# A change to a kernel

A Trainium2 kernel in raw Bass. Each change is traced through the code before it is run; then its result is given, and at the end why.

## The inputs

From the reference program:

~~~python
kernel_name = 'mk_adaln_d2_jaxref_r8_f3b2fb'
~~~

The reference program's inputs, by name, type and shape:

~~~text
L0_attn_x: float32 [2, 1024, 128]
L0_attn_WQ: float32 [128, 128]
L0_attn_WK: float32 [128, 128]
L0_attn_WV: float32 [128, 128]
L0_attn_WO: float32 [128, 128]
L0_ffn_gate_w: float32 [64, 128]
L0_ffn_gate_bias: float32 [64]
L0_ffn_eg_w: float32 [64, 64, 128]
L0_ffn_eu_w: float32 [64, 64, 128]
L0_ffn_ed_w: float32 [64, 128, 64]
L0_ffn_sg_w: float32 [128, 128]
L0_ffn_su_w: float32 [128, 128]
L0_ffn_sd_w: float32 [128, 128]
L0_c: float32 [2, 128]
L0_wmod: float32 [128, 768]
L1_attn_ln0_w: float32 [128]
L1_attn_ln0_b: float32 [128]
L1_attn_ln1_w: float32 [4, 128]
L1_attn_ln1_b: float32 [4, 128]
L1_attn_ln2_w: float32 [4, 128]
L1_attn_ln2_b: float32 [4, 128]
L1_attn_time_decay: float32 [4, 128]
L1_attn_time_first: float32 [4, 128]
L1_attn_tmk: float32 [4, 128]
L1_attn_tmv: float32 [4, 128]
L1_attn_tmr: float32 [4, 128]
L1_attn_Wk: float32 [4, 128, 128]
L1_attn_Wv: float32 [4, 128, 128]
L1_attn_Wr: float32 [4, 128, 128]
L1_attn_Wo: float32 [4, 128, 128]
L1_attn_cmk: float32 [4, 128]
L1_attn_cmr: float32 [4, 128]
L1_attn_Wck: float32 [4, 512, 128]
L1_attn_Wcv: float32 [4, 128, 512]
L1_attn_Wcr: float32 [4, 128, 128]
L1_ffn_gate_w: float32 [128, 8]
L1_ffn_w1: float32 [8, 128, 64]
L1_ffn_w2: float32 [8, 64, 128]
L1_ffn_w3: float32 [8, 128, 64]
L1_c: float32 [2, 128]
L1_wmod: float32 [128, 768]
~~~

## The kernel

This version passes the check below. Parts that the changes do not touch are left out, as marked.

~~~python
import math
from contextlib import ExitStack
import concourse.bass as bass
from concourse import mybir
ALU = mybir.AluOpType
ACT = mybir.ActivationFunctionType
F32 = mybir.dt.float32
BF16 = mybir.dt.bfloat16
AX_X = mybir.AxisListType.X
P = 128
B = 2
S = 1024
# ... lines 13 to 15 left out
NC = T // CH
# ... lines 17 to 32 left out
    def sem(self, name):
        return self.nc.alloc_semaphore(name)
class LnSems:
    def __init__(self, mem):
        self.centred = mem.sem("ln_centred")
        self.squared = mem.sem("ln_squared")
        self.variance = mem.sem("ln_variance")
        self.logged = mem.sem("ln_logged")
        self.rstd = mem.sem("ln_rstd")
        self.scaled = mem.sem("ln_scaled")
def chunk(c, n=CH):
    return slice(c * n, (c + 1) * n)
# ... lines 45 to 47 left out
def ln_centre(pe, G, n, src, par=None):
    par = n % 2 if par is None else par
    if not isinstance(n, int) or n >= 2:
        pe.wait_ge(G.ln.scaled, n - 1)
    pe.matmul(G.bank[par][:, :], G.centre[:, :], src, start=True, stop=True).then_inc(G.ln.centred, 1)
def ln_variance(pe, G, n, par=None):
    par = n % 2 if par is None else par
    pe.wait_ge(G.ln.squared, n + 1)
    if not isinstance(n, int) or n >= 2:
        pe.wait_ge(G.ln.rstd, n - 1)
    pe.matmul(G.bank[2 + par][:, :], G.mean[:, :], G.sq[:, par, :], start=True, stop=True)\
        .then_inc(G.ln.variance, 1)
def ln_square(act, G, n, par=None):
    par = n % 2 if par is None else par
    act.wait_ge(G.ln.centred, n + 1)
    if not isinstance(n, int) or n >= 2:
        act.wait_ge(G.ln.variance, n - 1)
    act.activation(G.sq[:, par, :], G.bank[par][:, :], ACT.Square).then_inc(G.ln.squared, 1)
def ln_rstd(act, G, n, par=None):
    par = n % 2 if par is None else par
    act.wait_ge(G.ln.variance, n + 1)
    if not isinstance(n, int) or n >= 2:
        act.wait_ge(G.ln.scaled, n - 1)
    act.activation(G.rs[:, par, :], G.bank[2 + par][:, :], ACT.Ln, bias=G.eps[:, 0:1])\
        .then_inc(G.ln.logged, 1)
    act.wait_ge(G.ln.logged, n + 1)
    act.activation(G.rs[:, par, :], G.rs[:, par, :], ACT.Exp, scale=-0.5).then_inc(G.ln.rstd, 1)
def ln_scale(dve, G, n, dst, w, par=None):
    par = n % 2 if par is None else par
    dve.wait_ge(G.ln.rstd, n + 1)
    dve.scalar_tensor_tensor(dst, G.bank[par][:, :], w, G.rs[:, par, :], ALU.mult, ALU.mult)\
        .then_inc(G.ln.scaled, 1)
class Global:
    pass
def stage_setup(nc, G, A):
    mem = G.mem
    with ExitStack() as ctx:
# ... lines 85 to 104 left out
        with nc.Block() as block:
# ... lines 106 to 121 left out
            def _(act):
# ... lines 123 to 133 left out
                for c in range(2):
                    ln_square(act, G, c)
# ... lines 136 to 164 left out
            def _(dve):
# ... lines 166 to 169 left out
                dve.tensor_scalar(G.centre[:, :], G.ident[:, :], -1.0 / P, None, ALU.add).then_inc(centre_done, 1)
# ... lines 171 to 190 left out
                dve.tensor_scalar(G.decay[:, :], G.decay[:, :], -1.0, None, ALU.mult).then_inc(w_kept, 1)
                dve.wait_ge(mod_psum, 1)
                dve.tensor_copy(G.mod[:, :, :, :],
                                G.bank[7][:, 0:24].rearrange("p (l j b) -> p l j b", l=2, j=6)).then_inc(mod_step, 1)
                dve.wait_ge(mod_step, 1)
                gates = G.mod[:, :, 2:6:3, :]
                ones = G.mod[:, :, 1:5:3, :]
                dve.tensor_scalar(sign[:, :, :, :], gates, 0.0, 2.0, ALU.is_ge, ALU.mult).then_inc(mod_step, 1)
                for l in range(2):
                    dve.scalar_tensor_tensor(mag[:, l], gates[:, l], -1.0, gates[:, l], ALU.mult, ALU.max)\
                        .then_inc(mod_step, 1)
                dve.tensor_scalar(ones, ones, 1.0, None, ALU.add).then_inc(mod_step, 1)
# ... lines 203 to 205 left out
                for l in range(2):
                    dve.scalar_tensor_tensor(gates[:, l], sign[:, l], -1.0, mag[:, l], ALU.add, ALU.mult)\
                        .then_inc(mod_done, 1)
            @block.tensor
            def _(pe):
# ... lines 211 to 227 left out
                for c in range(2):
                    ln_centre(pe, G, c, G.x[:, chunk(c)])
                for c in range(2):
                    ln_variance(pe, G, c)
# ... lines 232 to 241 left out
def stage_qkv(nc, G):
    mem = G.mem
    with ExitStack() as ctx:
# ... lines 245 to 248 left out
        h_done = mem.sem("h_done")
# ... lines 250 to 253 left out
        sa, ca = G.mod[:, 0, 0, :], G.mod[:, 0, 1, :]
        with nc.Block() as block:
            @block.tensor
            def _(pe):
                def project(c):
                    pe.wait_ge(h_done, c + 1)
# ... lines 260 to 270 left out
                for c in range(1, NC):
                    if c + 1 < NC:
                        ln_centre(pe, G, c + 1, G.x[:, chunk(c + 1)])
                    if c >= 2:
                        ln_variance(pe, G, c)
# ... lines 276 to 278 left out
            def _(act):
# ... lines 280 to 291 left out
                for c in range(1, NC):
                    if c + 1 < NC:
                        ln_square(act, G, c + 1)
# ... lines 295 to 299 left out
            def _(dve):
# ... lines 301 to 315 left out
                for c in range(NC):
                    b = c // 2
                    ln_scale(dve, G, c, h[:, chunk(c)], ca[:, b:b + 1])
                    dve.wait_ge(G.ln.scaled, c + 1)
                    dve.tensor_scalar(h[:, chunk(c)], h[:, chunk(c)], sa[:, b:b + 1], None, ALU.add)\
                        .then_inc(h_done, 1)
# ... lines 322 to 342 left out
                    sp.wait_ge(parts_out[1][par], 48)
                sp.wait_ge(G.ones_done, 1)
                load_group(sp, G, 0)
                store(2)
                store(3)
def load_group(sp, G, g):
    heads, tokens = bass.ds(HG * (g % 4), HG), bass.ds((g // 4) * S, S)
    for r in range(3):
        sp.dma_start(G.qa[3 * DK * r:3 * DK * (r + 1), g % RING, :, :], G.rows_d[0][:, heads, tokens])\
            .then_inc(G.qk_in, 16)
    sp.dma_start(G.ka[0:ROWS, g % RING, :, :], G.rows_d[1][:, heads, tokens]).then_inc(G.qk_in, 16)
def stage_attention(nc, G):
    mem = G.mem
    SCALE = 1.0 / math.sqrt(DK)
    PIECES = [(h, i, k0, min(CH, (i + 1) * P - k0), i if k0 == 0 else 4 + i)
              for h in range(HG) for i in range(8) for k0 in range(0, (i + 1) * P, CH)]
    NP = len(PIECES)
    UNITS = [(c, j, p) for c in range(2) for j in range(4 * c + 4) for p in range(2)]
    NU = len(UNITS)
# ... lines 362 to 368 stand in the diff
    assert at == NP
    TURN = next(u for u in range(NU) if SCHED[u][0].stop == NP) + 1
    PV_C0 = 9
    DEN_C0, OUT_C0 = PV_C0 + 2, PV_C0 + 5
    PROJECT = 8
    TAIL_DEN = 2
    with ExitStack() as ctx:
        m = Memory(nc, ctx)
        qa, ka, qk_in = G.qa, G.ka, G.qk_in
        va_g = [m.sb(f"va_g{i}", [P, 8, HG, 32]) for i in range(2)]
        pt = m.sb("pt", [P, 4, 2, CH])
        part_max = m.sb("part_max", [P, HG, 12])
        top = m.sb("top", [P, HG, 8])
        neg = m.sb("neg", [P, 3, HG, 8], BF16)
        neg_rest = m.sb("neg_rest", [P, 2, HG, 8])
        neg_t = m.sb("neg_t", [3 * HG * 8, P], BF16)
        acc = m.sb("acc", [P, 2, CH])
        rden = m.sb("rden", [P, 2, CH])
        v_in = mem.sem("v_in")
# ... lines 388 to 405 left out
        with nc.Block() as block:
# ... lines 407 to 445 left out
            def _(pe):
                def pieces(g, which):
                    for n in which:
                        h, i, k0, nk, _ = PIECES[n]
                        if not isinstance(g, int) or NP * g + n >= 2:
                            pe.wait_ge(piece_max, NP * g + n - 1)
# ... lines 452 to 523 left out
                pieces(0, range(NP))
# ... lines 525 to 555 left out
            def _(dve):
                def pieces(g, which):
                    for n in which:
                        h, i, k0, nk, slot = PIECES[n]
                        dve.wait_ge(piece_psum, NP * g + n + 1)
                        dve.tensor_reduce(part_max[:, h, slot:slot + 1], max_bank[n % 2][:, 0:nk], AX_X, ALU.max)\
                            .then_inc(piece_max, 1)
                def negate(g):
                    dve.wait_ge(piece_max, NP * (g + 1))
# ... lines 565 to 567 left out
                    dve.tensor_scalar(neg[:, 0, :, :], part_max[:, :, 0:8], -1.0, None, ALU.mult).then_inc(max_step, 1)
                    dve.wait_ge(max_step, 6 * g + 2)
                    dve.scalar_tensor_tensor(neg_rest[:, 0, :, :], part_max[:, :, 0:8], -1.0, neg[:, 0, :, :],
                                             ALU.mult, ALU.subtract).then_inc(max_step, 1)
# ... lines 572 to 586 left out
                def normalise(g, c):
                    dve.wait_ge(den_inv, 2 * g + c + 1)
                    dve.tensor_tensor(G.o[:, g % 4, bass.ds((g // 4) * S + c * CH, CH)], acc[:, c, :], rden[:, c, :],
                                      ALU.mult).then_inc(out_done, 1)
# ... lines 591 to 609 left out
                pieces(0, range(NP))
# ... lines 611 to 619 left out
def add_attention(dve, G, c):
    dve.wait_ge(G.wo_psum, c + 1)
    dve.scalar_tensor_tensor(G.x[:, chunk(c)], G.bank[5 if c == 1 else 4][:, :], G.mod[:, 0, 2, c // 2:c // 2 + 1],
                             G.x[:, chunk(c)], ALU.mult, ALU.add).then_inc(G.x_new, 1)
BIG = 3e38
def stage_router(nc, G, A):
    mem = G.mem
    E, GROUPS, KEEP_GROUPS, TOP = 64, 8, 4, 6
    PER = E // GROUPS
    with ExitStack() as ctx:
# ... lines 630 to 643 left out
        x_new, h_done = G.x_new, mem.sem("h2_done")
# ... lines 645 to 648 left out
        cb, sb_ = G.mod[:, 0, 4, :], G.mod[:, 0, 3, :]
        n0 = G.ln_count
        G.ln_count += NC
        with nc.Block() as block:
            @block.tensor
            def _(pe):
                def logits(c):
                    pe.wait_ge(h_done, c + 1)
                    if c >= 1:
                        pe.wait_ge(exp_done, c)
                    for t in range(4):
                        mm = pe.matmul(G.bank[5][:, chunk(t, E)], G.h[:, chunk(4 * c + t, P)], G.gate0[:, :],
                                       start=True, stop=True)
                    mm.then_inc(logit_psum, 1)
# ... lines 663 to 669 left out
                def norm(c):
                    pe.wait_ge(x_new, c + 1)
                    ln_centre(pe, G, n0 + c, G.x[:, chunk(c)])
                    ln_variance(pe, G, n0 + c)
                norm(0)
                norm(1)
                logits(0)
                project(pe, G, 2)
                logits(1)
                for c in range(2, NC):
                    norm(c)
                    if c + 1 < NC:
                        pe.wait_ge(x_new, c + 1)
                        project(pe, G, c + 1)
                    logits(c)
# ... lines 685 to 688 left out
            def _(act):
# ... lines 690 to 699 left out
                for c in range(2):
                    ln_square(act, G, n0 + c)
                    ln_rstd(act, G, n0 + c)
                exponentials(0)
                exponentials(1)
                for c in range(2, NC):
                    ln_square(act, G, n0 + c)
                    ln_rstd(act, G, n0 + c)
# ... lines 708 to 712 left out
            def _(dve):
# ... lines 714 to 718 left out
                def route(c):
                    t4 = slice(4 * c, 4 * c + 4)
                    sc = score[:, t4, :]
                    dve.wait_ge(exp_done, c + 1)
                    link(dve.tensor_scalar(sc, sc, 1.0, None, ALU.add))
                    link(dve.reciprocal(sc, sc))
                    link(dve.tensor_tensor(sc, sc, G.gate_bias[:, :].unsqueeze(1).to_broadcast([P, 4, E]), ALU.add))
# ... lines 726 to 734 left out
                    for t in range(4 * c, 4 * c + 4):
                        last = dve.tensor_tensor(wide[:, t, 0:E].rearrange("p (g e) -> p g e", g=GROUPS),
                                                 score[:, t, :].rearrange("p (g e) -> p g e", g=GROUPS),
                                                 gmask[:, t, :].unsqueeze(2).to_broadcast([P, GROUPS, PER]), ALU.mult)
# ... lines 739 to 743 left out
                    link(dve.tensor_reduce(total[:, t4, 0], best6[:, t4, 0:TOP], AX_X, ALU.add))
                    link(dve.tensor_scalar(total[:, t4, :], total[:, t4, :], 1e-8, None, ALU.add))
# ... lines 746 to 750 left out
                    link(dve.tensor_tensor(chosen[:, t4, :], chosen[:, t4, :], wide[:, t4, 0:E], ALU.mult))
                    dve.tensor_tensor(chosen[:, t4, :], chosen[:, t4, :], total[:, t4, :].to_broadcast([P, 4, E]),
                                      ALU.mult).then_inc(comb_done, 1)
# ... lines 754 to 757 left out
                def norm(c):
                    ln_scale(dve, G, n0 + c, G.h[:, chunk(c)], cb[:, c // 2:c // 2 + 1])
                    dve.wait_ge(G.ln.scaled, n0 + c + 1)
                    dve.tensor_scalar(G.h[:, chunk(c)], G.h[:, chunk(c)], sb_[:, c // 2:c // 2 + 1], None, ALU.add)\
                        .then_inc(h_done, 1)
                norm(0)
                norm(1)
                for c in range(NC):
# ... lines 766 to 768 left out
                    if c + 2 < NC:
                        norm(c + 2)
# ... lines 771 to 787 left out
def stage_experts(nc, G, A):
    mem = G.mem
    STEPS = 33
    with ExitStack() as ctx:
# ... lines 792 to 812 left out
        with nc.Block() as block:
# ... lines 814 to 887 left out
            def _(dve):
                def step(s, k, last=False):
                    for c in range(NC):
# ... lines 891 to 893 left out
                        dve.tensor_tensor(gu[:, c % 2, :], sg[:, c % 2, :], u_bank[:, :], ALU.mult).then_inc(gu_done, 1)
# ... lines 895 to 901 left out
                        else:
                            dve.tensor_tensor(hid[:, c, :], gu[:, c % 2, :], comb[k][:, chunk(c)], ALU.mult).then_inc(hid_done, 1)
                steps(dve, step)
                for c in range(NC):
                    dve.wait_ge(y_psum, 4 * (STEPS - 1) + c + 1)
                    dve.scalar_tensor_tensor(G.x[:, chunk(c)], y_bank[c][:, :], G.mod[:, 0, 5, c // 2:c // 2 + 1],
                                             G.x[:, chunk(c)], ALU.mult, ALU.add).then_inc(G.x_l0, 1)
# ... lines 909 to 917 left out
def stage_rwkv_in(nc, G, A):
    mem = G.mem
    with ExitStack() as ctx:
        m = Memory(nc, ctx)
        h = m.sb("h_mod", [P, T])
        h_done = mem.sem("h3_done")
        n0 = G.ln_count
        G.ln_count += 2 * NC
        ca, sa = G.mod[:, 1, 1, :], G.mod[:, 1, 0, :]
        w, b = G.vec[:, 44:45], G.vec[:, 45:46]
        CALLS = [(0, 0), (0, 1), (0, 2), (1, 0), (0, 3), (1, 1), (1, 2), (1, 3)]
        with nc.Block() as block:
# ... lines 930 to 934 left out
            def _(pe):
                for n, (which, c) in enumerate(CALLS):
                    if n >= 2:
                        ln_variance(pe, G, n0 + n - 1)
                    if which == 1:
                        pe.wait_ge(h_done, c + 1)
                    ln_centre(pe, G, n0 + n, (h if which else G.x)[:, chunk(c)])
                    if n == 1:
                        ln_variance(pe, G, n0)
                ln_variance(pe, G, n0 + 7)
            @block.scalar
            def _(act):
                for n in range(len(CALLS)):
                    if n >= 2:
                        ln_rstd(act, G, n0 + n - 1)
                    ln_square(act, G, n0 + n)
                    if n == 1:
                        ln_rstd(act, G, n0)
                ln_rstd(act, G, n0 + 7)
            @block.vector
            def _(dve):
                for n, (which, c) in enumerate(CALLS):
                    bb = c // 2
                    if which == 0:
                        ln_scale(dve, G, n0 + n, h[:, chunk(c)], ca[:, bb:bb + 1])
                        dve.wait_ge(G.ln.scaled, n0 + n + 1)
                        dve.tensor_scalar(h[:, chunk(c)], h[:, chunk(c)], sa[:, bb:bb + 1], None, ALU.add).then_inc(h_done, 1)
                    else:
                        ln_scale(dve, G, n0 + n, G.r[:, chunk(c)], w)
                        dve.wait_ge(G.ln.scaled, n0 + n + 1)
                        dve.tensor_scalar(G.r[:, chunk(c)], G.r[:, chunk(c)], b, None, ALU.add).then_inc(G.r_done, 1)
def stage_rwkv(nc, G, A):
    mem = G.mem
    WK, WV, WR, WO = 0, 1, 2, 3
    WCK, WCV, WCR = 0, 4, 8
    STEPS, ACT_STEPS = 17, 8
    LAST = 2 * LAYERS - 1
    with ExitStack() as ctx:
# ... lines 973 to 1002 left out
        r_new = mem.sem("rw_r_new")
        n0 = G.ln_count
        G.ln_count += 8 * LAYERS
        banks = G.psum3
        def seq(b, q):
            return slice(b * S + q * CH, b * S + (q + 1) * CH)
        def ln_time(u, q):
            return n0 + 4 * u - 2 + q
        def ln_channel(u, q):
            return n0 + 4 * u + (2 if isinstance(u, int) and u == LAST else 4) + q
# ... lines 1013 to 1018 left out
        with nc.Block() as block:
# ... lines 1020 to 1027 left out
            def _(pe):
# ... lines 1029 to 1044 left out
                def norm(number, b, ready):
                    for q in range(2):
                        ready(q)
                        ln_centre(pe, G, number(q), G.r[:, seq(b, q)], q)
                    for q in range(2):
                        ln_variance(pe, G, number(q), q)
# ... lines 1051 to 1061 left out
                            .then_inc(r_psum, 1)
                def channel_mix(u, last):
                    def up(q, j):
                        if 4 * q + j >= 2:
                            pe.wait_ge(relu_done, 8 * u + 4 * q + j - 1)
                        pe.matmul(G.bank[4 + j % 2][:, :], wt_c[:, WCK + j, :], mix_c[:, 0, q, :], start=True, stop=True)\
                            .then_inc(f_psum, 1)
                    def down(q, j):
                        pe.wait_ge(kf_done, 8 * u + 4 * q + j + 1)
                        if q == 0 and j == 0:
                            if last:
                                pe.wait_ge(r_new, 2 * u + 2)
                            else:
                                pe.wait_ge(r_kept, u + 2)
                        mm = pe.matmul(G.bank[6 + q][:, :], wt_c[:, WCV + j, :], kf[:, j, q, :], start=(j == 0), stop=(j == 3))
                        if j == 3:
                            mm.then_inc(kv_psum, 1)
                    if not last:
                        pe.wait_ge(k_kept, 2 * u + 4)
                        pe.wait_ge(v_kept, 2 * u + 4)
# ... lines 1082 to 1088 stand in the diff
                    for j in range(4):
                        up(0, j)
                    gate(0)
                    pe.wait_ge(mixed_c, 2 * u + 2)
                    up(1, 0)
                    up(1, 1)
                    gate(1)
                    for j in range(4):
                        down(0, j)
                        if j < 2:
                            up(1, j + 2)
                    for j in range(4):
                        down(1, j)
                def body(l, b, last=False):
                    u = 2 * l + b
                    for q in range(2):
                        if not last:
                            pe.wait_ge(r_new, 2 * u + q + 1)
                            ln_centre(pe, G, ln_time(u + 1, q), G.r[:, seq(1 - b, q)], q)
                        output(u, q)
                        if not last:
                            ln_variance(pe, G, ln_time(u + 1, q), q)
                    if not last:
                        if b == 0:
                            turn_c(l, u)
# ... lines 1114 to 1119 stand in the diff
                        else:
                            pe.wait_ge(a_kept, l + 2)
                        kvr(u + 1)
                    channel_mix(u, last)
                turn_a(0)
                norm(lambda q: n0 + q, 0, lambda q: None)
                pe.wait_ge(a_kept, 1)
                kvr(0)
                layers(pe, body)
            @block.scalar
            def _(act):
                def norm(number):
                    for q in range(2):
                        ln_square(act, G, number(q), q)
                    for q in range(2):
                        ln_rstd(act, G, number(q), q)
                def keep_a(l):
                    act.wait_ge(a_turned, l + 1)
                    act.copy(wt_a[:, :, :].rearrange("p j m -> p (j m)"), G.bank[6][:, :]).then_inc(a_kept, 1)
                def keep_c(l):
# ... lines 1140 to 1174 left out
                        f = 8 * u + 4 * q + j
                        act.wait_ge(f_psum, f + 1)
                        if 4 * q + j >= 2:
                            act.wait_ge(kf_done, f - 1)
                        act.activation(rl[:, j % 2, :], G.bank[4 + j % 2][:, :], ACT.Relu).then_inc(relu_done, 1)
                def receptance(u):
                    act.wait_ge(r_kept, u + 1)
                    act.activation(sr[:, :], sr[:, :], ACT.Sigmoid).then_inc(sr_done, 1)
                def gate(u):
                    act.wait_ge(cr_psum, 2 * u + 2)
                    act.activation(sc[:, :, :], banks[:, 2:4, :], ACT.Sigmoid).then_inc(sc_done, 1)
                def body(l, b, last=False):
                    u = 2 * l + b
                    if not last:
                        for q in range(2):
                            ln_square(act, G, ln_time(u + 1, q), q)
                            ln_rstd(act, G, ln_time(u + 1, q), q)
                        if b == 0:
                            keep_c(l)
# ... lines 1194 to 1199 stand in the diff
                    gate_part(2 * u + (1 if last else 2), diff_c, vec_c, CMR, mix_c[:, 1])
                    if not last:
                        keep_r(u + 1)
                    relus(u, 0, range(2))
                    if not last:
                        decays(u + 1)
                    relus(u, 0, range(2, 4))
                    if not last:
                        weights(u + 1)
                    relus(u, 1, range(2))
                    if not last:
                        receptance(u + 1)
                    gate(u)
                    load_act_set(nc, act, EXP_LN_SET)
                    relus(u, 1, range(2, 4))
                    if not last:
                        inverse(u + 1)
                keep_a(0)
                norm(lambda q: n0 + q)
# ... lines 1219 to 1228 left out
            def _(pool):
                def gate_mix(b, call, mix):
                    for q in range(2):
                        pool.wait_ge(part_mixed, 2 * call + q + 1)
                        pool.tensor_tensor(mix[:, q, :], mix[:, q, :], hp[:, b, q * CH:(q + 1) * CH], ALU.add)\
                            .then_inc(mixed_p, 1)
                def term_2(u):
                    pool.wait_ge(wa, ACT_STEPS * u + 3)
                    pool.wait_ge(v_kept, 2 * u + 2)
                    pool.tensor_tensor(n2[:, :], e2[:, :], v_s[:, :], ALU.mult).then_inc(wp, 1)
                def squares(u, q):
                    for j in range(4):
                        pool.wait_ge(relu_done, 8 * u + 4 * q + j + 1)
                        pool.tensor_tensor(kf[:, j, q, :], rl[:, j % 2, :], rl[:, j % 2, :], ALU.mult).then_inc(kf_done, 1)
# ... lines 1243 to 1255 left out
            def _(dve):
# ... lines 1257 to 1267 left out
                def mixes(b, number, call, diff, vec, w, bias, weights, mix, mixed, between=lambda: None):
                    here = [hp[:, b, 1 + q * CH:1 + (q + 1) * CH] for q in range(2)]
                    before = [hp[:, b, q * CH:(q + 1) * CH] for q in range(2)]
                    ln_scale(dve, G, number(0), here[0], vec[:, w:w + 1], 0)
                    between()
                    ln_scale(dve, G, number(1), here[1], vec[:, w:w + 1], 1)
                    for q in range(2):
                        dve.wait_ge(G.ln.scaled, number(q) + 1)
                        dve.tensor_scalar(here[q], here[q], vec[:, bias:bias + 1], None, ALU.add).then_inc(h_step, 1)
# ... lines 1277 to 1279 left out
                    for q in range(2):
                        dve.wait_ge(h_step, 4 * call + 3 + q)
                        for i, tm in enumerate(weights):
                            last = dve.scalar_tensor_tensor(mix[:, i, q, :], diff[:, q, :], vec[:, tm:tm + 1], before[q],
                                                            ALU.mult, ALU.add)
# ... lines 1285 to 1287 left out
                def recurrence(u):
                    at = STEPS * u
# ... lines 1290 to 1292 left out
                    dve.tensor_tensor_scan(nxt, w.to_broadcast([P, S]), k_s[:, :], -1e38, ALU.add, ALU.max).then_inc(wd, 1)
                    dve.wait_ge(wd, at + 1)
                    dve.tensor_tensor(e2b[:, :], k_s[:, :], nxt, ALU.subtract).then_inc(wd, 1)
                    dve.scalar_tensor_tensor(e1b[:, :], prev, w, nxt, ALU.add, ALU.subtract).then_inc(wd, 1)
                    dve.scalar_tensor_tensor(num[:, :], k_s[:, :], first, prev, ALU.add, ALU.subtract).then_inc(wd, 1)
                    dve.wait_ge(wd, at + 4)
# ... lines 1299 to 1302 left out
                    dve.tensor_tensor(den[:, :], e2b[:, :], v_s[:, :], ALU.mult).then_inc(wd, 1)
                    dve.wait_ge(wa, ACT_STEPS * u + 2)
                    dve.tensor_tensor_scan(bb[:, 1:S + 1], e1b[:, :], e2b[:, :], 0.0, ALU.mult, ALU.add).then_inc(wd, 1)
                    dve.wait_ge(wd, at + 7)
                    dve.tensor_tensor_scan(aa[:, 1:S + 1], e1b[:, :], den[:, :], 0.0, ALU.mult, ALU.add).then_inc(wd, 1)
                    dve.wait_ge(wd, at + 9)
                    dve.wait_ge(wa, ACT_STEPS * u + 4)
                    dve.tensor_tensor(den[:, :], e1[:, :], bb[:, 0:S], ALU.mult).then_inc(wd, 1)
                    dve.tensor_tensor(num[:, :], e1[:, :], aa[:, 0:S], ALU.mult).then_inc(wd, 1)
                    dve.wait_ge(wd, at + 10)
                    for q in range(2):
                        dve.tensor_tensor(den[:, chunk(q)], den[:, chunk(q)], e2[:, chunk(q)], ALU.add).then_inc(wd, 1)
                    dve.wait_ge(wp, u + 1)
                    dve.wait_ge(wd, at + 11)
                    dve.tensor_tensor(num[:, :], num[:, :], n2[:, :], ALU.add).then_inc(wd, 1)
                    dve.wait_ge(wd, at + 14)
                    dve.wait_ge(sr_done, u + 1)
                    dve.tensor_tensor(num[:, :], num[:, :], sr[:, :], ALU.mult).then_inc(wd, 1)
                def finish(u):
                    dve.wait_ge(wd, STEPS * u + 15)
                    for q in range(2):
                        dve.wait_ge(wa, ACT_STEPS * u + 6 + 2 * q)
                        dve.tensor_tensor(rw[:, chunk(q)], num[:, chunk(q)], den[:, chunk(q)], ALU.mult).then_inc(wd, 1)
                def gated(u, b, q):
                    dve.wait_ge(sc_done, u + 1)
                    dve.wait_ge(kv_psum, 2 * u + q + 1)
                    dve.tensor_tensor(kvs[:, q, :], sc[:, q, :], G.bank[6 + q][:, :], ALU.mult).then_inc(kv_step, 1)
                    dve.wait_ge(kv_step, 2 * u + q + 1)
                    dve.tensor_tensor(G.r[:, seq(b, q)], G.r[:, seq(b, q)], kvs[:, q, :], ALU.add).then_inc(r_new, 1)
                def body(l, b, last=False):
                    u = 2 * l + b
                    def residual(q):
                        dve.wait_ge(o_psum, 2 * u + q + 1)
                        dve.tensor_tensor(G.r[:, seq(b, q)], G.r[:, seq(b, q)], G.bank[4 + q][:, :], ALU.add)\
                            .then_inc(r_mid, 1)
# ... lines 1338 to 1343 stand in the diff
                        if b == 1:
# ... lines 1345 to 1350 stand in the diff
                    if not last:
                        finish(u + 1)
                    gated(u, b, 1)
                dve.memset(hp[:, :, 0:1], 0.0).then_inc(start, 1)
                dve.memset(pp[:, 0:1], -1e38).then_inc(start, 1)
                dve.memset(aa[:, 0:1], 0.0).then_inc(r_new, 1)
                dve.memset(bb[:, 0:1], 0.0).then_inc(r_new, 1)
                dve.wait_ge(start, 2)
                dve.wait_ge(r_new, 2)
                vectors_a(0)
                time_mix(0, 0, lambda q: n0 + q, 0)
# ... lines 1362 to 1367 stand in the diff
    PAIRS = E // 2
    NN = PAIRS * NC
    with ExitStack() as ctx:
        m = Memory(nc, ctx)
        w1, w3 = m.sb("w1", [P, E, 64]), m.sb("w3", [P, E, 64])
        w2 = m.sb("w2", [P, PAIRS, P])
        logit = m.sb("logit", [P, NT, E])
        wide, wide_out = m.sb("wide2", [P, NT, 14]), m.sb("wide2_out", [P, NT, 14])
        best, pick = m.sb("best2", [P, NT, 8]), m.sb("pick2", [P, NT, 8])
        total = m.sb("total2", [P, NT, 1])
        chosen = m.sb("chosen2", [P, NT, E])
# ... lines 1379 to 1391 stand in the diff
        G.ln_count += NC
        out_d = out.rearrange("b (t p) c -> p (b t) c", p=P)
        with nc.Block() as block:
            @block.sync
            def _(sp):
                for dst, name in ((w1, "w1"), (w3, "w3")):
                    sp.dma_start(dst[:, :, :], A["L1_ffn_" + name].rearrange("e d h -> d e h")).then_inc(w_in, 16)
                sp.dma_start(w2[:, :, :], A["L1_ffn_w2"].rearrange("(p e) h d -> (e h) p d", e=2)).then_inc(w_in, 16)
                for c in range(NC):
                    sp.wait_ge(o_kept, c + 1)
                    sp.dma_start(out_d[:, 4 * c:4 * c + 4, :], o_tok[:, 4 * c:4 * c + 4, :]).then_inc(o_out, 16)
                sp.wait_ge(o_out, 16 * NC)
            @block.tensor
            def _(pe):
                def centre(c):
                    pe.wait_ge(x_new, c + 1)
                    ln_centre(pe, G, n0 + c, G.x[:, chunk(c)])
                def logits(c):
                    pe.wait_ge(h_done, c + 1)
                    for t in range(4 * c, 4 * c + 4):
                        mm = pe.matmul(G.bank[4][:, chunk(t, E)], G.h[:, chunk(t, P)], G.gate1[:, :], start=True, stop=True)
                    mm.then_inc(logit_psum, 1)
                def factors(n):
                    c, p = n // PAIRS, n % PAIRS
                    if n >= 2:
                        pe.wait_ge(cs_done, n - 1)
                    for t in range(4):
                        for e in range(2):
                            mm = pe.matmul(c_bank[n % 2][chunk(e, 64), chunk(t, P)],
                                           chosen[:, 4 * c + t, 2 * p + e:2 * p + e + 1].to_broadcast([P, 64]),
                                           G.ident[:, :], start=True, stop=True)
                    mm.then_inc(c_psum, 1)
                def down(n):
                    c, p = n // PAIRS, n % PAIRS
                    pe.wait_ge(hid_done, n + 1)
                    if p == 0 and c >= 2:
                        pe.wait_ge(x_fin, c - 1)
                    pe.matmul(y_bank[c % 2][:, :], w2[:, p, :], hid[:, n % 2, :], start=(p == 0), stop=(p == PAIRS - 1),
                              skip_group_check=True).then_inc(y_psum, 1)
                def turn(c):
                    pe.wait_ge(x_fin, c + 1)
                    if c >= 2:
                        pe.wait_ge(o_kept, c - 1)
# ... lines 1435 to 1448 stand in the diff
                factors(0)
                for n in range(NN):
                    c, p = n // PAIRS, n % PAIRS
                    if n >= 1:
                        pe.wait_ge(gs_done, n)
                    pe.matmul(g_bank, w1[:, 2 * p:2 * p + 2, :].rearrange("p e h -> p (e h)"), G.h[:, chunk(c)],
                              start=True, stop=True).then_inc(g_psum, 1)
                    if n >= 2:
                        down(n - 2)
                    if n >= 1:
                        pe.wait_ge(us_done, n)
                    pe.matmul(u_bank, w3[:, 2 * p:2 * p + 2, :].rearrange("p e h -> p (e h)"), G.h[:, chunk(c)],
                              start=True, stop=True).then_inc(u_psum, 1)
                    if n + 1 < NN:
                        factors(n + 1)
                    if p == 2 and c >= 1:
                        turn(c - 1)
                down(NN - 2)
                down(NN - 1)
# ... lines 1468 to 1480 stand in the diff
                    act.wait_ge(c_psum, n + 1)
                    if n >= 2:
                        act.wait_ge(us_done, n - 1)
                    act.copy(cs[:, n % 2, :], c_bank[n % 2]).then_inc(cs_done, 1)
                def keep_out(c):
                    act.wait_ge(o_psum, c + 1)
                    act.copy(o_tok[:, 4 * c:4 * c + 4, :], o_bank[c % 2].rearrange("p (t m) -> p t m", t=4)).then_inc(o_kept, 1)
                keep_factors(0)
                for n in range(NN):
                    c, p = n // PAIRS, n % PAIRS
                    if n + 1 < NN:
                        keep_factors(n + 1)
                    act.wait_ge(gs_done, n + 1)
                    act.activation(sg[:, n % 2, :], gs[:, n % 2, :], ACT.Silu).then_inc(silu_done, 1)
                    if p == 3 and c >= 1:
                        keep_out(c - 1)
                keep_out(NC - 1)
            @block.vector
            def _(dve):
                count = [0]
                def link(ins):
# ... lines 1502 to 1517 stand in the diff
                dve.tensor_tensor(logit[:, :, :], logit[:, :, :], total[:, :, :].to_broadcast([P, NT, E]), ALU.subtract)\
                    .then_inc(shifted, 1)
                dve.wait_ge(exp_done, 1)
                link(dve.tensor_reduce(total[:, :, 0], logit[:, :, :], AX_X, ALU.add))
                link(dve.reciprocal(total[:, :, :], total[:, :, :]))
                link(dve.tensor_tensor(wide[:, :, 0:E], logit[:, :, :], total[:, :, :].to_broadcast([P, NT, E]), ALU.mult))
                for t in range(NT):
                    last = dve.max(best[:, t, :], wide[:, t, 0:E])
                link(last)
                link(dve.tensor_copy(pick[:, :, 0:TOP], best[:, :, 0:TOP]))
                for t in range(NT):
                    last = dve.match_replace(wide_out[:, t, :], pick[:, t, :], wide[:, t, :], -BIG)
                link(last)
                link(dve.tensor_tensor(chosen[:, :, :], wide_out[:, :, 0:E], wide[:, :, 0:E], ALU.not_equal))
                dve.tensor_tensor(chosen[:, :, :], chosen[:, :, :], wide[:, :, 0:E], ALU.mult).then_inc(comb_done, 1)
                def join(n):
                    dve.wait_ge(silu_done, n + 1)
                    dve.wait_ge(us_done, n + 1)
                    if n >= 2:
                        dve.wait_ge(y_psum, n - 1)
                    dve.tensor_tensor(hid[:, n % 2, :], sg[:, n % 2, :], us[:, n % 2, :], ALU.mult).then_inc(hid_done, 1)
                def residual(c):
                    dve.wait_ge(y_psum, PAIRS * (c + 1))
                    dve.scalar_tensor_tensor(G.x[:, chunk(c)], y_bank[c % 2], gb[:, c // 2:c // 2 + 1],
                                             G.x[:, chunk(c)], ALU.mult, ALU.add).then_inc(x_fin, 1)
                for n in range(NN):
# ... lines 1544 to 1546 left out
                    dve.tensor_tensor(gs[:, n % 2, :], g_bank, cs[:, n % 2, :], ALU.mult).then_inc(gs_done, 1)
# ... lines 1548 to 1550 left out
                    dve.tensor_tensor(us[:, n % 2, :], u_bank, cs[:, n % 2, :], ALU.mult).then_inc(us_done, 1)
# ... lines 1552 to 1562 left out
def build(nc, A, out, stop=99):
    G = Global()
    with ExitStack() as ctx:
        mem = G.mem = Memory(nc, ctx)
        psum = ctx.enter_context(nc.psum_tensor("psum", [P, 8, CH], F32))
        G.bank = [psum[:, i, :] for i in range(8)]
        G.pair = [psum[:, 0:2, :], psum[:, 2:4, :]]
        G.ident = mem.sb("ident", [P, P])
        G.identb = mem.sb("identb", [P, P], BF16)
        G.mask_qk = mem.sb("mask_qk", [P, P], BF16)
        G.mask_kq = mem.sb("mask_kq", [P, P], BF16)
        G.den_row = mem.sb("den_row", [P, P])
        G.mean = mem.sb("mean", [P, P])
        G.centre = mem.sb("centre", [P, P])
        G.eps = mem.sb("eps", [P, 1])
        G.x = mem.sb("x", [P, T])
        G.vec = mem.sb("vec", [P, 46])
        G.decay = mem.sb("decay", [P, LAYERS])
        G.mod = mem.sb("mod", [P, 2, 6, B])
        G.gate0 = mem.sb("gate0", [P, 64])
        G.gate1 = mem.sb("gate1", [P, 8])
        G.gate_bias = mem.sb("gate_bias", [P, 64])
        G.wqkv = mem.sb("wqkv", [P, 3, P])
        G.wo_t = mem.sb("wo_t", [P, 4, P])
        G.sq = mem.sb("ln_sq", [P, 2, CH])
        G.rs = mem.sb("ln_rs", [P, 2, CH])
        G.ln = LnSems(mem)
        G.raw = [mem.sb(f"moe_raw{k}", [P, 3, P]) for k in range(2)]
# ... lines 1591 to 1596 stand in the diff
        G.rows_d = [nc.dram_tensor("rows_q", [3 * DK, H, T], BF16).ap(),
                    nc.dram_tensor("rows_k", [ROWS, H, T], BF16).ap()]
        with ExitStack() as attn:
            m = Memory(nc, attn)
            G.qa = m.sb("qa", [ROWS + 3, RING, HG, S], BF16)
            G.ka = m.sb("ka", [96, RING, HG, S], BF16)
            G.part = m.sb("part", [P, 2, 3, 2, CH], BF16)
            G.parts_out = [[mem.sem(f"parts_out_{n}{par}") for par in range(2)] for n in "qk"]
            G.va = m.sb("va", [P, NG, 8, HG, 32])
            G.v_pad = mem.sem("v_pad")
            G.ones_done = mem.sem("ones_done")
            G.wo_psum, G.x_new = mem.sem("wo_psum"), mem.sem("x_new")
            G.qk_in = mem.sem("qk_in")
            stage_setup(nc, G, A)
            if stop == 0:
                return dump(nc, G, out, G.x[:, :])
            G.o = m.sb("o", [P, 4, T])
            stage_qkv(nc, G)
            if stop == 1:
                return dump(nc, G, out, G.va[:, 0:2, :, :, :].rearrange("p g t h r -> p (g t h r)"))
# ... lines 1617 to 1625 left out
        G.r = mem.sb("r", [P, T])
        G.raw_a, G.raw_c = mem.sb("raw_a", [P, 4, P]), mem.sb("raw_c", [P, 9, P])
        G.a_in, G.c_in = mem.sem("rw_a_in"), mem.sem("rw_c_in")
# ... lines 1629 to 1653 left out
~~~

## The check

Each version is built for the chip and then run in the instruction-level simulator with its race detector on. The run must end, and the outputs must be finite and agree with the reference within bounds. A version can fail by a data race, a semaphore race, a deadlock, NaN or inf, wrong values, a read of memory that it has not written, or a refusal by the build. The simulator fills memory that was never written with NaN and refuses most reads of bytes that still belong to an earlier tile.

## Change 1, to the kernel above

~~~diff
--- before.py
+++ after.py
@@ -362,7 +362,7 @@
     NQ = NU // 2
     SCHED, at = [], 0
     for u in range(NU):
-        front = range(at, min(NP, at + (6 if u == 0 else 1)))
+        front = range(at, min(NP, at + (5 if u == 0 else 1)))
         back = range(front.stop, min(NP, front.stop + 1))
         SCHED.append((front, back))
         at = back.stop
@@ -1082,7 +1082,7 @@
                     def gate(q):
                         pe.wait_ge(mixed_p, 4 * u + (2 if last else 4) + q + 1)
                         if q == 0:
-                            pe.wait_ge(G.ln.rstd, ln_channel(u, 1) + 1)
+                            pe.wait_ge(G.ln.rstd, ln_channel(u, 1) + (3 if last else 1))
                         pe.matmul(G.bank[2 + q][:, :], wt_c[:, WCR, :], mix_c[:, 1, q, :], start=True, stop=True)\
                             .then_inc(cr_psum, 1)
                     pe.wait_ge(mixed_c, 2 * u + 1)
@@ -1114,6 +1114,12 @@
                         else:
                             turn_a(l + 1)
                     norm(lambda q: ln_channel(u, q), b, lambda q: pe.wait_ge(r_mid, 2 * u + q + 1))
+                    if last:
+                        for c in range(2):
+                            pe.wait_ge(G.x_l1, c + 1)
+                            ln_centre(pe, G, G.ln_count + c, G.x[:, chunk(c)])
+                        for c in range(2):
+                            ln_variance(pe, G, G.ln_count + c)
                     if not last:
                         if b == 0:
                             pe.wait_ge(c_kept, 3 * (l + 1))
@@ -1194,6 +1200,8 @@
                         else:
                             keep_a(l + 1)
                     norm(lambda q: ln_channel(u, q))
+                    if last:
+                        norm(lambda q: G.ln_count + q)
                     if not last:
                         gate_part(2 * u + 1, diff_a, vec_a, TMR, mix_a[:, 2])
                         keep_kv(u + 1)
@@ -1338,6 +1346,8 @@
                     residual(0)
                     if last:
                         residual(1)
+                        for c in range(2):
+                            add_rwkv(dve, G, c)
                     if b == 0:
                         vectors_c(l)
                     if not last:
@@ -1345,6 +1355,9 @@
                             vectors_a(l + 1)
                         time_mix(u + 1, 1 - b, lambda q: ln_time(u + 1, q), 2 * u + 1, lambda: residual(1))
                     mixes(b, lambda q: ln_channel(u, q), 2 * u + (1 if last else 2), diff_c, vec_c, LN2W, LN2B, (CMK,), mix_c, mixed_c)
+                    if last:
+                        for c in range(2):
+                            modulate(dve, G, G.ln_count + c, c)
                     if not last:
                         recurrence(u + 1)
                     gated(u, b, 0)
@@ -1362,6 +1375,14 @@
                 recurrence(0)
                 finish(0)
                 layers(dve, body)
+def add_rwkv(dve, G, c):
+    dve.scalar_tensor_tensor(G.x[:, chunk(c)], G.r[:, chunk(c)], G.mod[:, 1, 2, c // 2:c // 2 + 1],
+                             G.x[:, chunk(c)], ALU.mult, ALU.add).then_inc(G.x_l1, 1)
+def modulate(dve, G, n, c):
+    b = slice(c // 2, c // 2 + 1)
+    ln_scale(dve, G, n, G.h[:, chunk(c)], G.mod[:, 1, 4, b])
+    dve.wait_ge(G.ln.scaled, n + 1)
+    dve.tensor_scalar(G.h[:, chunk(c)], G.h[:, chunk(c)], G.mod[:, 1, 3, b], None, ALU.add).then_inc(G.h_l1, 1)
 def stage_last(nc, G, A, out):
     mem = G.mem
     E, TOP = 8, 2
@@ -1379,13 +1400,13 @@
         cs, gs, us, sg, hid = (m.sb(n, [P, 2, CH]) for n in ("l_cs", "l_gs", "l_us", "l_sg", "l_hid"))
         o_tok = m.sb("o_tok", [P, NT, P])
         w_in = mem.sem("l_w_in")
-        x_new, h_done = mem.sem("l_x_new"), mem.sem("l_h_done")
+        x_new, h_done = G.x_l1, G.h_l1
         logit_psum, step, shifted, exp_done = mem.sem("l_logit"), mem.sem("l_step"), mem.sem("l_shifted"), mem.sem("l_exp")
         comb_done = mem.sem("l_comb")
         c_psum, g_psum, u_psum, y_psum = mem.sem("l_c"), mem.sem("l_g"), mem.sem("l_u"), mem.sem("l_y")
         cs_done, gs_done, us_done, silu_done, hid_done = (mem.sem(n) for n in ("l_cs_d", "l_gs_d", "l_us_d", "l_silu_d", "l_hid_d"))
         x_fin, o_psum, o_kept, o_out = mem.sem("l_x_fin"), mem.sem("l_o"), mem.sem("l_o_kept"), mem.sem("l_o_out")
-        ga, cb, sb_, gb = (G.mod[:, 1, j, :] for j in (2, 4, 3, 5))
+        gb = G.mod[:, 1, 5, :]
         y_bank, o_bank = G.bank[0:2], G.bank[2:4]
         g_bank, u_bank, c_bank = G.bank[5], G.bank[6], (G.bank[4], G.bank[7])
         n0 = G.ln_count
@@ -1435,14 +1456,12 @@
                     for t in range(4):
                         mm = pe.transpose(o_bank[c % 2][:, chunk(t, P)], G.x[:, chunk(4 * c + t, P)], G.ident[:, :])
                     mm.then_inc(o_psum, 1)
-                centre(0)
-                centre(1)
-                for c in range(NC):
-                    ln_variance(pe, G, n0 + c)
-                    if c >= 1:
-                        if c + 1 < NC:
-                            centre(c + 1)
-                        logits(c - 1)
+                centre(2)
+                centre(3)
+                ln_variance(pe, G, n0 + 2)
+                ln_variance(pe, G, n0 + 3)
+                for c in range(NC - 1):
+                    logits(c)
                 logits(NC - 1)
                 pe.wait_ge(w_in, 48)
                 pe.wait_ge(comb_done, 1)
@@ -1468,13 +1487,10 @@
                 turn(NC - 1)
             @block.scalar
             def _(act):
-                ln_square(act, G, n0)
-                for c in range(NC):
-                    if c == 0:
-                        ln_square(act, G, n0 + 1)
+                for c in range(2, NC):
+                    ln_square(act, G, n0 + c)
+                for c in range(2, NC):
                     ln_rstd(act, G, n0 + c)
-                    if 1 <= c < NC - 1:
-                        ln_square(act, G, n0 + c + 1)
                 act.wait_ge(shifted, 1)
                 act.activation(logit[:, :, :], logit[:, :, :], ACT.Exp).then_inc(exp_done, 1)
                 def keep_factors(n):
@@ -1502,16 +1518,12 @@
                     count[0] += 1
                     ins.then_inc(step, 1)
                     dve.wait_ge(step, count[0])
-                for c in range(NC):
-                    dve.scalar_tensor_tensor(G.x[:, chunk(c)], G.r[:, chunk(c)], ga[:, c // 2:c // 2 + 1],
-                                             G.x[:, chunk(c)], ALU.mult, ALU.add).then_inc(x_new, 1)
+                for c in range(2, NC):
+                    add_rwkv(dve, G, c)
                 link(dve.memset(wide[:, :, E:14], BIG))
                 link(dve.memset(pick[:, :, TOP:8], BIG))
-                for c in range(NC):
-                    ln_scale(dve, G, n0 + c, G.h[:, chunk(c)], cb[:, c // 2:c // 2 + 1])
-                    dve.wait_ge(G.ln.scaled, n0 + c + 1)
-                    dve.tensor_scalar(G.h[:, chunk(c)], G.h[:, chunk(c)], sb_[:, c // 2:c // 2 + 1], None, ALU.add)\
-                        .then_inc(h_done, 1)
+                for c in range(2, NC):
+                    modulate(dve, G, n0 + c, c)
                 dve.wait_ge(logit_psum, NC)
                 link(dve.tensor_copy(logit[:, :, :], G.bank[4][:, 0:NT * E].rearrange("p (t e) -> p t e", t=NT)))
                 link(dve.tensor_reduce(total[:, :, 0], logit[:, :, :], AX_X, ALU.max))
@@ -1591,6 +1603,7 @@
         G.raw_in = [mem.sem(f"moe_raw_in{k}") for k in range(2)]
         G.h = mem.sb("h", [P, T])
         G.x_l0, G.r_done = mem.sem("x_l0"), mem.sem("r_done")
+        G.x_l1, G.h_l1 = mem.sem("x_l1"), mem.sem("h_l1")
         G.ln_count = NC
         G.comb_d = nc.dram_tensor("comb_rows", [64, T], F32).ap()
         G.psum3 = psum
~~~

### Trace

1. Hunks in order.
 - Attention schedule: the first front range goes from 6 to 5. `SCHED` and `TURN` move.
 - `gate(q)` on PE: the `G.ln.rstd` wait rises by 2 in the last body (banks 2, 3).
 - PE last body: two `ln_centre` and two `ln_variance`, numbers `G.ln_count + c` (banks 0 to 3, `G.x`, `G.x_l1`).
 - ACT last body: `norm(lambda q: G.ln_count + q)` (`G.sq`, `G.rs`).
 - DVE last body: `add_rwkv` for c = 0, 1 after `residual(1)` (`G.r`, `G.x`), then `modulate` for c = 0, 1 after `mixes` (`G.h`).
 - Two new helper functions.
 - `stage_last`: `x_new`, `h_done` become `G.x_l1`, `G.h_l1`. `ga`, `cb`, `sb_` go.
 - `stage_last` PE, ACT and DVE keep only chunks 2 and 3 of the norm.
 - `build` allocates the two semaphores.

2. Schedule. Each head has 4 + 8 = 12 pieces. `neg_t` has 3*HG*8 partitions and V is packed as HG by 32, which fits HG = 4, so NP = 48. NU = (4 + 8)*2 = 24. Before: `at` is 7 after u=0, 47 after u=20, and u=21 has front 47..48, so TURN = 22. After: `at` is 6 after u=0 and 46 after u=20. u=21 has front 46..47 and back 47..48, and u=22 has an empty front with stop 48, so TURN = 23. `assert at == NP` holds and 23 is still a unit index. The lines using `TURN` are left out. `negate` still opens with `dve.wait_ge(piece_max, NP * (g + 1))`, so it cannot read early maxima. Nothing printed fails.

3. Numbering. With n0 of `stage_rwkv`, let N = n0 + 8*LAYERS, which is `G.ln_count` after the `+=`. `ln_channel(LAST, q)` = n0 + 4*(2L-1) + 2 + q = N - 2 + q. The new numbers N, N+1 follow directly. Every earlier increment is a multiple of 4, so N is even and `n % 2` equals the q passed on ACT. `stage_last` takes n0 = N and works on N+2, N+3. The numbers are consistent.

4. Banks 0 and 1. Does `ln_centre(N)` overwrite bank 0 before the channel norm is scaled? It waits `G.ln.scaled` >= N-1, which numbers 0..N-2 satisfy, including N-2 in bank 0. `ln_centre(N+1)` waits for N, covering N-1 in bank 1. Closed by `pe.wait_ge(G.ln.scaled, n - 1)`.

5. Banks 2 and 3. `ln_variance(N)` waits squared N+1 and rstd N-1, so the Ln read of N-2 is over. The receptance matmul then writes the same banks. The changed wait is N-1+3 = N+2, which is rstd of N+1 complete. Both Ln reads are finished. The raised constant closes this.

6. `G.sq` and `G.rs`. `ln_square(N)` waits variance N-1, so slot 0 is free. `ln_rstd(N)` waits scaled N-1, so `rs` slot 0 has been consumed. Closed.

7. Can the last body deadlock? DVE: residual(0), residual(1), add_rwkv(0), add_rwkv(1), mixes, modulate, gated. PE: outputs, channel norm (r_mid), new centres (x_l1 1 and 2, plus scaled N-1 and N). The scales come from `mixes`, which needs only rstd N-1 and N from ACT. ACT reaches these before its second norm. PE then issues variances N, N+1, ACT gives rstd N+2, and `modulate` proceeds. `gated` comes after `modulate`, and no printed `modulate` wait depends on `gated`. No cycle.

8. `G.x` and `G.h`. PE reads `G.x` chunk c only after `pe.wait_ge(G.x_l1, c + 1)`. `modulate` adds in place after `dve.wait_ge(G.ln.scaled, n + 1)`. Both semaphores exist in `build` before the stages run.

9. `add_rwkv` reads `G.r`. The old read came in `stage_last`, a later stage with its own Block. Now it sits inside the RWKV body. Chunks 0 and 1 belong to batch 0, while the last body has b = 1. Their final writer is `gated(LAST-1, 0, q)`: `dve.tensor_tensor(G.r[:, seq(b, q)], ... ALU.add).then_inc(r_new, 1)`. Is that write ordered before the new read?

10. DVE order across the boundary: body(LAYERS-1, 0) ends with `finish(LAST)`, then `gated(LAST-1, 0, 1)`, whose last instruction W writes `G.r` chunk 1. Next come `o_psum` >= 2*LAST+1, residual(0), `o_psum` >= 2*LAST+2, residual(1), add_rwkv(0), add_rwkv(1). The last of these reads the bytes of W. The two memsets put `r_new` at 2, so W raises it to 2 + 2*(LAST-1) + 2 = 2*LAST + 2. No printed DVE instruction between W and the read waits for that value.

11. Could `o_psum` carry the order? PE waits `pe.wait_ge(r_new, 2 * u + q + 1)` before `output` only under `if not last`. In the last body it is skipped. What `output` needs is `rw`, written by `finish(LAST)`, which DVE issued before W. That signal does not cover W. The body of `output` is left out, but the passing code has `if last: pe.wait_ge(r_new, 2 * u + 2)` in `down(0, 0)`. That wait would be redundant if `output` already held it. It is also issued after the new centres, which themselves wait for `add_rwkv`, so it cannot help.

12. Chunk 0: its writer is followed in `gated(.., 1)` by `dve.wait_ge(kv_step, ...)` on a later DVE instruction, so a completion signal past that write is seen. Chunk 1 has no such later wait.

13. Does same-engine order suffice? The Trainium skill's VectorE page warns that the DRAIN does not make a same-engine read after write safe. It also measures that one intervening DVE op removes the stale read on the chip, and three stand here, so silicon would likely return right values. The check, however, uses a race detector. The code waits in such places even over intervening ops: `dve.wait_ge(wd, at + 11)` guards `num` after two `den` adds, and `finish` waits `wd` 15 for `num` with `gated` between. Those waits fit a detector that wants a semaphore edge. Whether this one does is not stated by the skill, which leaves some doubt.

14. `stage_last`. `centre(2)` waits x_l1 3, reached by DVE's add_rwkv(2), and `ln_centre(N+2)` waits scaled N+1, met by modulate(0). ACT squares N+2, N+3 and then takes both rstds, matching PE's two centres followed by two variances. `logits(0)` and `logits(1)` find `G.h_l1` already at 2, and logits 2 and 3 wait for 3 and 4. `logit_psum` still reaches 4 on bank 4. Closed.

15. Weighing. Numbering, banks 0 to 3, the norm handshakes and `stage_last` hold together. The open place is `add_rwkv(dve, G, 1)` reading `G.r` chunk 1, which `gated(LAST-1, 0, 1)` wrote with no later `r_new` wait on any printed path. The values would probably be right, so the expected failure is the detector reporting an unordered write and read of `G.r`. The residual doubt is the left-out `output` body and the detector's treatment of one engine's queue.

Verdict before the run: it fails with a data race (chance of passing: 27 in 100).

### Result

The version failed with a data race.

~~~text
RaceCondition: Single-core race (core 0)
READ(r) without proper synchronization with prior op WRITE(r) which is DVE instruction #1289, but this READ is only synchronized with DVE instructions through #1288.
Prior Instruction I-8321 : DVE TensorTensor wait:S[rw_kv_step]>=14 out=[dt.float32@r_set+512:[[2048, 128], [1, 512]]] in=[dt.float32@r_set+512:[[2048, 128], [1, 512]], dt.float32@kvs_set+512:[[1024, 128], [1, 512]]] op=AluOpType.add  update:S[rw_r_new]++1
Current Instruction I-8327 : DVE TensorScalarPtr out=[dt.float32@x_set+512:[[2048, 128], [1, 512]]] in=[dt.float32@r_set+512:[[2048, 128], [1, 512]], dt.float32@mod_set+16:[[24, 128], [1, 1]], dt.float32@x_set+512:[[2048, 128], [1, 512]]] op0=AluOpType.mult reverse0=False op1=AluOpType.add reverse1=False apply_transpose=False is_tensor_scalar_addr=False is_scalar_tensor_tensor=True is_tensor_tensor_scan=False negate_second_output=False  update:S[x_l1]++1
~~~

## Trying a fix

Step 10 found it: I-8321 is W, `gated` with u = 6 and q = 1 (`rw_kv_step` >= 14), and I-8327 is `add_rwkv(dve, G, 1)`. DVE is covered through #1288; W is #1289. The repair needs `r_new` at 16, which is 2 * 7 + 2, before that read.

~~~diff
--- before.py
+++ after.py
@@ -1347,4 +1347,5 @@
                     if last:
                         residual(1)
+                        dve.wait_ge(r_new, 2 * u + 2)
                         for c in range(2):
                             add_rwkv(dve, G, c)
~~~

The two memsets and the fourteen `gated` writes before the last body bring `r_new` to exactly 16, all issued earlier on DVE, so the wait ends and covers W. The last body's own increments come after it, so they cannot race with it. Chunks 2 and 3 are read in a later Block. The remaining risk is a hidden fault in the moved norm or in left-out lines; steps 4 to 7 speak against one. Chance of passing: 88 in 100.

The patched version passed the check.

The run confirms that a wait for `r_new` at 16 orders the write before the read, and the check found no second fault behind the race; the patched version was not run on a chip. The patch cures the fault and keeps all of the change. Its wait also stands before `add_rwkv(dve, G, 0)`, which needs no wait for chunk 1, though W is already ahead in the same DVE queue. The wait could also stand between the two `add_rwkv` calls. `r_new` at 16 is not the only signal that would serve: the message counts DVE coverage by instruction number, so a wait for the `r_mid` increment of `residual(0)`, which comes after W, should cover W too; that was not run.

## Why change 1 failed

The deciding rule comes from the message: DVE queue order does not count as synchronisation, even across intervening DVE instructions. Before the change the read of `G.r` stood in `stage_last`, in a later Block than the write. On a chip harm is unlikely: the VectorE page of the Trainium skill says DRAIN alone does not make such a read safe, but reports that one intervening DVE op removed the staleness, and three stand here.

The trace in hindsight. The forecast was right. Steps 10 to 12 decided it, and they hold: they name the writer and the reader, and show why chunk 0 is covered while chunk 1 is not. Step 11 inferred the left-out `output` body from the later `r_new` wait in `down(0, 0)`; the message agrees that nothing there carried the order. Step 13 left open whether the detector wants a semaphore edge across intervening ops on one engine; the message settles that it does. Step 2 rested partly on left-out `TURN` lines, and the patched version passed with that schedule.

To carry over. When a read moves from a later Block into an earlier body, find the last writer of each chunk and, before the new read, a wait or an explicit drain that can end only once that write has completed. The count may be the writer's own or, as for chunk 0 with `kv_step`, that of a later compute instruction on the same DVE queue. An earlier place in the same DVE queue does not satisfy this checker, even with other DVE instructions between.
